# A change to a kernel

A Trainium2 kernel in raw Bass. Each change is traced through the code before it is run; then its result is given, and at the end why.

## The inputs

From the reference program:

~~~python
kernel_name = 'mk_metaformer_d1_conv_nchw384_r4_bbacc4'
~~~

The reference program's inputs, by name, type and shape:

~~~text
x: float32 [4, 96, 56, 56]
L0_conv_xl: float32 [1]
L0_conv_qkv_w: float32 [288, 96]
L0_conv_proj_w: float32 [96, 96]
L0_conv_proj_b: float32 [96]
L0_ffn_gate_w: float32 [96, 4]
L0_ffn_gate_b: float32 [4]
L0_ffn_w1: float32 [4, 96, 384]
L0_ffn_b1: float32 [4, 384]
L0_ffn_w2: float32 [4, 384, 96]
L0_ffn_b2: float32 [4, 96]
~~~

## The kernel

This version passes the check below. Parts that the changes do not touch are left out, as marked.

~~~python
from contextlib import ExitStack
import numpy as np
import concourse.bass as bass
from concourse import mybir
F32 = mybir.dt.float32
F16 = mybir.dt.float16
I32 = mybir.dt.int32
ALU = mybir.AluOpType
ACT = mybir.ActivationFunctionType
AX = mybir.AxisListType
B, C, H, W = 4, 96, 56, 56
SP = 8
G = H // SP
GP = G + 2
N = G * G
K9 = 3 * GP
PT = 2 * W
TU = SP * W // PT
UT = TU * PT
T = G * TU
IMG = H * W
TOK = B * IMG
HEADS = 8
HD = C // HEADS
HALF = 64
ZONE = 32
GROUPS = HEADS * ZONE // 128
E = 4
HID = 4 * C
CH = HID // 128
CB = C + 1
WS = 64.0
BANK = 512
NEG = -1.0e30
AW = GP * GP + GP
CE = C + E
XC = CE + 1
XR = C + G
NLOG = K9 + E
HALF_T = (0, 16, T)
SLOTS = G * E
ALL = B * SLOTS
FW = UT + 128 - PT
NTMP = 4
def constants():
# ... lines 46 to 54 left out
    table = np.concatenate([np.eye(128), centre, onehot, zone, below, rank], axis=1)
    inner = np.zeros((GP, GP))
    inner[1:-1, 1:-1] = 1.0
    row = np.concatenate([inner.reshape(-1), np.zeros(AW - GP * GP)])[None]
    cells = ((np.arange(IMG) % W) // SP)[None, :] == np.arange(G)[:, None]
# ... lines 60 to 67 stand in the diff
        def sem(name):
            return ctx.enter_context(nc.semaphore(name))
        tab = sb("tab", [128, table.shape[1]])
# ... lines 71 to 74 left out
        ident = cut(128)
# ... lines 76 to 79 left out
        zeros = sb("zeros", [PT, XC])
# ... lines 81 to 91 left out
        b2_st = sb("b2_st", [1, E * C])
        b2_hl = sb("b2_hl", [128, E * C], F16)
        b2_low = sb("b2_low", [1, E * C], F16)
        xt = sb("xt", [PT, B, T, XC])
        xch = sb("xch", [XR, IMG])
# ... lines 97 to 100 left out
        cellw = sb("cellw", [PT, T, G])
        st2 = sb("st2", [PT, T, 6])
        mom2 = sb("mom2", [PT, 5, T])
        rstd2 = sb("rstd2", [PT, T])
        mr = sb("mr", [PT, T])
# ... lines 106 to 108 left out
        sfw = sb("sfw", [XR, G, NLOG])
# ... lines 110 to 128 left out
        xs = sb("xs", [PT, T, C])
        x16 = sb("x16", [PT, T, 2, C], F16)
        xhl = sb("xhl", [CB, 2, 2, IMG], F16)
        gl = sb("gl", [PT, 2, T, E])
        gs = sb("gs", [PT, 3, T])
# ... lines 134 to 140 stand in the diff
        w1_st = stage[0:CB, 0:E * HID]
        w2_st = stage[:, E * HID:E * HID + E * CH * C]
        ps = ctx.enter_context(nc.psum_tensor("ps", [128, 8, BANK], F32))
        names = """
# ... lines 145 to 151 stand in the diff
            side_done side_act side_dve z_done hh_ready h_ready hl_ready y_done y_read sum_done
            norm1_step norm2_step attn_step gate_step weights_step""".split()
        S = {n: sem(n) for n in names}
        Y, SIDE = 6, 7
# ... lines 156 to 187 stand in the diff
            return "side_" + READER[v[1]]
        def reads_up_to(v):
            return sum(reader_of(u) == reader_of(v) for u, _ in visits[0:number[v] + 1])
# ... lines 191 to 196 stand in the diff
        def half_tiles(k):
            return HALF_T[k], HALF_T[k + 1]
        def project_rows(k):
            return (range(0, 5), range(5, G))[k]
        @block.sync
        def _(sp):
            def load_tokens(b):
                for part, t0, t1 in (("a", 0, T // 2), ("b", T // 2, T)):
                    sp.dma_start(xt[:, b, t0:t1, :], xtok[:, b, t0:t1, :]).then_inc(S[f"x{part}_in{b}"], 16)
            def load_channels(b):
# ... lines 207 to 223 stand in the diff
                                 rows_of(b, r)[:, :, 0:C]).then_inc(S["out_stored"], 16)
            sp.wait_ge(S["out_stored"], B * G * 16)
        @block.gpsimd
# ... lines 227 to 238 stand in the diff
                pool.wait_ge(S["aff_ready"], b + 1)
                pool.tensor_tensor(affr[:], aff[:], rstd1[:].unsqueeze(2).to_broadcast([PT, T, K9]), ALU.mult
                                   ).then_inc(S["affr_ready"], 1)
# ... lines 242 to 245 left out
            def tokens_low(b, r):
                pool.wait_ge(S["xs_ready"], b * G + r + 1)
                pool.wait_ge(S["xhi_ready"], b * G + r + 1)
                rows = slice(r * TU, (r + 1) * TU)
                pool.tensor_tensor(x16[:, rows, 1, :], xs[:, rows, :], x16[:, rows, 0, :], ALU.subtract
                                   ).then_inc(S["xlo_ready"], 1)
            def add_expert(i):
                b, slot = divmod(i, SLOTS)
                rows = rows_of(b, slot // E)[:, :, 0:C]
                pool.wait_ge(S["y_read"], i + 1)
                if i > 0:
# ... lines 257 to 290 stand in the diff
            def split_weights():
                act.wait_ge(S["weights_in"], 64)
                act.activation(w1_hi[:], w1_st, ACT.Copy, scale=WS).then_inc(S["w_hi"], 1)
                act.activation(w2_hi[:].rearrange("p a c -> p (a c)"), w2_st, ACT.Copy, scale=WS
                               ).then_inc(S["w_hi"], 1)
                act.activation(b2_hl[0:1, :], b2_st[:], ACT.Copy, scale=WS).then_inc(S["w_hi"], 1)
            def cells_centred(b):
                bank = opened((b, "CEN", 0))
                for i in range(3):
                    ins = act.copy(sfw[0:C, :, i * GP:(i + 1) * GP],
                                   bank[0:C, i * GP:(i + G) * GP].rearrange("p (r j) -> p r j", j=GP))
                ins.then_inc(S["side_act"], 1)
# ... lines 303 to 325 left out
            def heads_turned(b):
                bank = opened((b, "HET", 0))
                act.copy(aoT[0:C, 0:GP * GP].rearrange("p (i j) -> p i j", j=GP)[:, 1:G + 1, 1:G + 1],
                         bank[0:C, 0:N].rearrange("p (i j) -> p i j", j=G)).then_inc(S["side_act"], 1)
            def projected(b, k):
                rows = project_rows(k)
                bank = opened((b, "PRO", k))
                units = slice(rows[0], rows[-1] + 1)
                act.copy(so[0:ZONE, units, :], bank[0:ZONE, 0:len(rows) * CE].rearrange("p (n c) -> p n c", c=CE)
# ... lines 335 to 352 stand in the diff
                bank = opened((b, "TRN", r))
                if r == 0 and b >= 2:
                    act.wait_ge(S["z_done"], (b - 1) * SLOTS)
                act.copy(xhl[0:C, b % 2, :, r * UT:(r + 1) * UT],
                         bank[0:C, 0:UT].bitcast(F16).rearrange("p (h n) -> p h n", h=2)).then_inc(S["side_act"], 1)
# ... lines 358 to 360 left out
            def side_read(v):
                b, kind, k = v
                if kind == "CEN":
                    cells_centred(b)
                elif kind == "AFT":
                    affinities_turned(b, k)
                elif kind == "SUPT":
                    super_turned(b)
                elif kind == "PRT":
                    probabilities_turned(b)
                elif kind == "HET":
                    heads_turned(b)
                elif kind == "PRO":
                    projected(b, k)
                elif kind == "TRN":
                    tokens_turned(b, k)
            def hidden_high(i):
# ... lines 378 to 387 stand in the diff
                    act.wait_ge(S["weights_set"], 1)
# ... lines 389 to 395 stand in the diff
            split_weights()
            affinities_turned(0, 0)
# ... lines 398 to 401 left out
            attention_exponentials(0)
            probabilities_turned(0)
# ... lines 404 to 445 stand in the diff
                def __init__(self, name):
                    self.sem, self.n = S[name], 0
                def mark(self, ins):
                    ins.then_inc(self.sem, 1)
# ... lines 450 to 471 left out
            def variance(s, st, m, eps):
                s.mark(dve.tensor_tensor(m[:, 0, :], st[:, :, 1], st[:, :, 4], ALU.subtract))
                s.link(dve.tensor_tensor(m[:, 1, :], st[:, :, 2], st[:, :, 5], ALU.add))
                s.mark(dve.scalar_tensor_tensor(out=m[:, 2, :], in0=m[:, 0, :], scalar=0.25, in1=m[:, 0, :],
                                                op0=ALU.mult, op1=ALU.mult))
# ... lines 477 to 487 stand in the diff
            def deviation_begin(b):
                dve.wait_ge(S["affr_ready"], b)
                n1.settle()
                variance(n1, st1, mom1, 1e-6).then_inc(S["var_ready"], 1)
# ... lines 492 to 500 stand in the diff
                                  ALU.mult).then_inc(S["cell_ready"], 1)
            def cells_summed(b):
                bank = opened((b, "SF", 0))
                dve.tensor_copy(sg[:].rearrange("p (i j) -> p i j", j=GP)[:, 1:G + 1, 1:G + 1],
                                bank[0:C, 0:N].rearrange("p (i j) -> p i j", j=G)).then_inc(S["side_dve"], 1)
            def logits(b, k):
                t0, t1 = half_tiles(k)
                if b > 0 and k == 0:
                    dve.wait_ge(S["aff_hi"], 2 * b)
                    dve.wait_ge(S["aff_lo"], b)
                    dve.wait_ge(S["affr_ready"], b)
                z = opened((b, "LOG", k))[0:PT, 0:(t1 - t0) * NLOG].rearrange("p (t n) -> p t n", n=NLOG)
                n1.mark(dve.tensor_tensor(aff[:, t0:t1, :], z[:, :, 0:K9], per_token(rc[:, t0:t1], K9), ALU.mult))
                dve.tensor_copy(xt[:, b, t0:t1, C:CE], z[:, :, K9:NLOG]).then_inc(S["side_dve"], 1)
            def affinity_peaks():
                n1.settle()
                n1.mark(dve.tensor_reduce(affs[:, 0, :], aff[:], AX.X, ALU.max))
# ... lines 518 to 531 left out
                dve.tensor_tensor(affr[:], aff[:], per_token(rstd1[:], K9), ALU.mult).then_inc(S["affr_ready"], 1)
# ... lines 533 to 580 left out
            def pixel_statistics(b, r):
                dve.wait_ge(S["side_dve"], reads_up_to((b, "PIX", r)))
                for t in range(r * TU, (r + 1) * TU):
                    ins = dve.bn_stats(st2[:, t, :], xt[:, b, t, 0:C])
                n2.mark(ins)
# ... lines 586 to 589 left out
            def pixel_deviation(b):
                if b > 0:
                    dve.wait_ge(S["xs_ready"], b * G)
# ... lines 593 to 598 stand in the diff
                g = gl[:, b % 2, :, :]
                if b >= 2:
                    dve.wait_ge(S["y_read"], (b - 1) * SLOTS)
                n2.settle()
                gt.link(dve.tensor_tensor(g, xt[:, b, :, C:CE], over_experts(rstd2[:]), ALU.mult))
                gt.link(dve.tensor_tensor(g, g, gate_bb[0:PT, :].unsqueeze(1).to_broadcast([PT, T, E]), ALU.add))
                gt.link(dve.tensor_reduce(gs[:, 0, :], g, AX.X, ALU.max))
                dve.tensor_tensor(g, g, over_experts(gs[:, 0, :]), ALU.subtract).then_inc(S["gate_shifted"], 1)
            pair = gc[:].rearrange("p t (e j) -> p t e j", e=E)
            def gate_probabilities(b):
                g = gl[:, b % 2, :, :]
                dve.wait_ge(S["gate_exp"], b + 1)
                gt.link(dve.tensor_reduce(gs[:, 1, :], g, AX.X, ALU.add))
                gt.link(dve.reciprocal(gs[:, 1, :], gs[:, 1, :]))
                gt.link(dve.tensor_tensor(g, g, over_experts(gs[:, 1, :]), ALU.mult))
            def gate_pairs(b):
# ... lines 615 to 618 left out
            def gate_ranks(b):
# ... lines 620 to 622 left out
            def gate_chosen(b):
# ... lines 624 to 644 left out
            def side_read(v):
# ... lines 646 to 664 left out
            def low_part(i):
                dve.wait_ge(S["h_ready"], i + 1)
# ... lines 667 to 673 stand in the diff
                r, e = divmod(slot, E)
                dve.wait_ge(S["y_done"], i + 1)
# ... lines 676 to 679 left out
                dve.tensor_tensor(tmp[:, i % NTMP, :, :],
                                  ps[0:PT, Y, 0:TU * C].rearrange("p (t c) -> p t c", c=C),
                                  gl[:, b % 2, r * TU:(r + 1) * TU, e].unsqueeze(2).to_broadcast([PT, TU, C]),
                                  ALU.mult).then_inc(S["y_read"], 1)
            dve.memset(zeros[:], 0.0).then_inc(S["zeros_set"], 1)
            dve.memset(sg[:], 0.0).then_inc(S["zeros_set"], 1)
            dve.memset(b2_hl[:], 0.0).then_inc(S["zeros_set"], 1)
# ... lines 687 to 693 stand in the diff
            dve.tensor_copy(gate_c[:], ps[0:C, 0, 0:E]).then_inc(S["gatew_set"], 1)
            dve.wait_ge(S["gatew_set"], 1)
            dve.tensor_copy(sfw[0:C, :, K9:NLOG], gate_c[:].unsqueeze(1).to_broadcast([C, G, E])
                            ).then_inc(S["gatew_set"], 1)
            dve.wait_ge(S["gatew_done"], 2)
            dve.tensor_copy(wproj_sb[:, C:CE], ps[0:CB, 1, 0:E]).then_inc(S["gatew_set"], 1)
# ... lines 700 to 702 left out
            affinity_peaks()
            affinity_shift()
            affinity_sums(0)
# ... lines 706 to 777 stand in the diff
                u = before_in_bank(v)
# ... lines 779 to 816 stand in the diff
                o = bank((b, "AFT", k))
                for j in range(min(2, G - 2 * k) * TU):
                    ins = pe.transpose(o[0:3 * ZONE, j * PT // 2:(j + 1) * PT // 2].bitcast(F16),
                                       aff16[:, 2 * k * TU + j, :], ident16[0:PT, 0:PT])
                ins.then_inc(S["side_done"], 1)
# ... lines 822 to 837 left out
            def scores(b):
                pe.wait_ge(S["side_dve"], reads_up_to((b, "QKV", 0)))
                o = bank((b, "SCO", 0))
                for g in range(GROUPS):
                    for h in range(4):
                        ins = pe.matmul(o[g * HALF:(g + 1) * HALF, h * N:(h + 1) * N], qm[:, g, h, :], kk[:, g, :],
# ... lines 844 to 863 left out
            def project(b, k):
# ... lines 865 to 867 left out
                for n, r in enumerate(project_rows(k)):
                    ins = pe.matmul(o[0:ZONE, n * CE:(n + 1) * CE], aoT[:, r * GP:r * GP + ZONE], wproj_sb[:],
                                    start=True, stop=True)
                ins.then_inc(S["side_done"], 1)
            def pixels(b, r):
# ... lines 873 to 877 left out
                for j in range(TU):
                    c0 = r * UT + j * PT
                    ins = pe.matmul(o[0:PT, j * CE:(j + 1) * CE], affT[:, c0:c0 + PT], so[:, r, :], start=True,
                                    stop=True)
                ins.then_inc(S["side_done"], 1)
            def turn_tokens(b, r):
                pe.wait_ge(S["xhi_ready"], b * G + r + 1)
                pe.wait_ge(S["xlo_ready"], b * G + r + 1)
                o = bank((b, "TRN", r))
                for half in range(2):
                    for j in range(TU):
                        c0 = (half * UT + j * PT) // 2
# ... lines 890 to 905 stand in the diff
                    turn_super(b)
                elif kind == "SUPT":
# ... lines 908 to 924 left out
            def first_layer(i):
                b, slot = divmod(i, SLOTS)
                r, e = divmod(slot, E)
                if e == 0:
                    pe.wait_ge(S["side_act"], reads_up_to((b, "TRN", r)))
                if i >= 2:
                    pe.wait_ge(S["h_ready"], i - 1)
                for c in range(CH):
                    w0 = e * HID + c * 128
                    for n, (ww, half) in enumerate(((w1_hi, 0), (w1_hi, 1), (w1_lo, 0))):
                        ins = pe.matmul(ps[:, CH * (i % 2) + c, 0:UT], ww[:, w0:w0 + 128],
                                        xhl[:, b % 2, half, r * UT:(r + 1) * UT], start=(n == 0), stop=(n == 2))
                ins.then_inc(S["z_done"], 1)
            def second_layer(i):
# ... lines 939 to 942 left out
                pe.matmul(y, ones16[:], b2_hl[:, e * C:(e + 1) * C].unsqueeze(1).to_broadcast([128, TU, C]),
                          start=True, stop=False, skip_group_check=True)
                pe.wait_ge(S["hh_ready"], i + 1)
# ... lines 946 to 952 stand in the diff
                    for c in range(CH):
                        ins = pe.matmul(y[:, j, :], hl[:, i % 2, c, j * PT:j * PT + 128], w2_hi[:, e * CH + c, :],
                                        start=False, stop=(j == TU - 1 and c == CH - 1), skip_group_check=True)
                ins.then_inc(S["y_done"], 1)
            pe.wait_ge(S["tab_in"], 16)
            pe.wait_ge(S["gatew_in"], 32)
            pe.matmul(ps[0:C, 0, 0:E], centring, gate_st[:], start=True, stop=True).then_inc(S["gatew_done"], 1)
            pe.wait_ge(S["zeros_set"], 3)
# ... lines 961 to 986 stand in the diff
    import concourse.bacc as bacc
# ... lines 988 to 994 stand in the diff
    wqkv = np.concatenate([wqk.reshape(C, -1), wqkv[:, 2].reshape(C, C)], axis=1)
    arrays = {
        "x": lay(np.asarray(x).transpose(1, 0, 2, 3).reshape(C, TOK)),
        "xtok": lay(np.concatenate([np.asarray(x).reshape(B, C, T, PT).transpose(3, 0, 2, 1),
                                    np.zeros((PT, B, T, XC - C), np.float32)], axis=3)),
        "table": table,
# ... lines 1001 to 1006 stand in the diff
        "projx": lay(np.concatenate([np.asarray(L0_conv_proj_w), np.asarray(L0_conv_proj_b)[:, None]], axis=1)),
        "gate_w": lay(L0_ffn_gate_w),
# ... lines 1009 to 1021 left out
~~~

## The check

Each version is built for the chip and then run in the instruction-level simulator with its race detector on. The run must end, and the outputs must be finite and agree with the reference within bounds. A version can fail by a data race, a semaphore race, a deadlock, NaN or inf, wrong values, a read of memory that it has not written, or a refusal by the build. The simulator fills memory that was never written with NaN and refuses most reads of bytes that still belong to an earlier tile.

## Change 1, to the kernel above

~~~diff
--- before.py
+++ after.py
@@ -60,8 +60,10 @@
     col = np.tile(np.arange(GP), 3)
     near = np.where(np.abs(col[None] - (np.arange(G) + 1)[:, None]) <= 1, 0.0, NEG)
     near = np.tile(np.concatenate([near, np.zeros((G, E))], axis=1), (1, G))
-    return (table.astype(np.float32), row.astype(np.float32), cells.astype(np.float32), near.astype(np.float32))
-def build(nc, x, xtok, table, inner, cells, near, wqkv, wproj, bproj, projx, gate_w, gate_b, w1, b1, w2, b2, out):
+    ones = np.tile(np.concatenate([np.ones(IMG), np.zeros(IMG)]), 2)[None]
+    return (table.astype(np.float32), row.astype(np.float32), cells.astype(np.float32), near.astype(np.float32),
+            ones.astype(np.float16))
+def build(nc, x, xtok, table, inner, cells, near, ones, wqkv, wproj, bproj, projx, gate_w, gate_b, w1, b1, w2, b2, out):
     with ExitStack() as ctx:
         def sb(name, shape, dt=F32):
             return ctx.enter_context(nc.sbuf_tensor(name, shape, dt))
@@ -134,7 +136,7 @@
         gc = sb("gc", [PT, T, E * E])
         ga = sb("ga", [PT, 2, T, E])
         h32 = sb("h32", [128, 2, CH, UT])
-        hh = sb("hh", [128, 2, CH, FW], F16)
+        hh = sb("hh", [128, 3, CH, FW], F16)
         hl = sb("hl", [128, 2, CH, FW], F16)
         tmp = sb("tmp", [PT, NTMP, TU, C])
         stage = h32[:].rearrange("p i c n -> p (i c n)")
@@ -145,7 +147,7 @@
             tab_in small_in gatew_in weights_in near_in cells_in xa_in0 xa_in1 xa_in2 xa_in3
             xb_in0 xb_in1 xb_in2 xb_in3
             xch_in b2_moved out_stored
-            zeros_set pool_set ident16_set gatew_done gatew_set w_hi weights_set
+            ones_in zeros_set pool_set ident16_set gatew_done gatew_set w_hi weights_set
             var_ready rstd_ready cell_ready shifted exp_ready aff_ready affr_ready
             aff_hi aff_lo prob_ready so_hi so_mid norm_ready xs_ready xhi_ready xlo_ready
             gate_shifted gate_exp gate_ready
@@ -156,32 +158,40 @@
         READER = {"SF": "dve", "CEN": "act", "LOG": "dve", "SFT": "dve", "AFT": "act", "SUP": "dve", "SUPT": "act",
                   "QKV": "dve", "SCO": "dve", "PRT": "act", "HEA": "dve", "HET": "act", "PRO": "dve", "PIX": "dve",
                   "TRN": "act"}
-        FIRST = ([("SF", 0), ("CEN", 0), ("LOG", 0), ("LOG", 1), ("SFT", 0), ("AFT", 0), ("SUP", 0), ("AFT", 1),
-                  ("SUPT", 0), ("AFT", 2), ("QKV", 0), ("AFT", 3), ("SCO", 0), ("PRT", 0), ("HEA", 0), ("HET", 0),
-                  ("PRO", 0), ("PRO", 1)] + [("PIX", r) for r in range(G)] + [("TRN", 0)])
-        NEXT = {(0, 0): ("SF", 0), (1, 0): ("CEN", 0), (2, 0): ("LOG", 0), (2, 1): ("LOG", 1), (8, 0): ("SFT", 0),
-                (9, 0): ("SUP", 0), (9, 1): ("AFT", 0), (10, 0): ("SUPT", 0), (10, 1): ("AFT", 1),
-                (11, 0): ("QKV", 0), (11, 1): ("AFT", 2), (12, 0): ("SCO", 0), (12, 1): ("AFT", 3),
-                (14, 0): ("PRT", 0), (15, 0): ("HEA", 0), (16, 0): ("HET", 0), (17, 0): ("PRO", 0),
-                (17, 1): ("PRO", 1), (18, 1): ("PIX", 0), (19, 0): ("PIX", 1), (19, 1): ("PIX", 2),
-                (20, 0): ("PIX", 3), (20, 1): ("PIX", 4), (21, 0): ("PIX", 5), (21, 1): ("PIX", 6),
-                (26, 0): ("TRN", 0)}
-        SAME = {(0, 1): ("TRN", 1), (3, 0): ("TRN", 2), (4, 0): ("TRN", 3), (5, 0): ("TRN", 4), (13, 0): ("TRN", 5),
-                (16, 1): ("TRN", 6)}
-        assert not set(NEXT) & set(SAME)
+        BEFORE = ([(0, "SF", 0), (0, "CEN", 0), (0, "LOG", 0), (0, "LOG", 1), (0, "SFT", 0), (0, "AFT", 0),
+                   (0, "SUP", 0), (0, "AFT", 1), (0, "SUPT", 0), (0, "AFT", 2), (0, "QKV", 0), (0, "AFT", 3),
+                   (0, "SCO", 0), (0, "PRT", 0), (0, "HEA", 0), (0, "HET", 0), (0, "PRO", 0), (0, "PRO", 1)]
+                  + [(0, "PIX", r) for r in range(G)] + [(1, "SF", 0), (1, "CEN", 0), (0, "TRN", 0)])
+        BETWEEN = [(0, "TRN", 1), (1, "LOG", 0), (1, "LOG", 1)]
+        TABLE = {(0, 0): (0, "TRN", 2), (1, 0): (0, "TRN", 3), (2, 0): (0, "TRN", 4),
+                 (4, 0): (1, "SFT", 0, 0, 4), (4, 1): (1, "SFT", 0, 1, 4), (5, 0): (1, "SFT", 0, 2, 4),
+                 (5, 1): (1, "SFT", 0, 3, 4), (6, 0): (1, "SUP", 0), (6, 1): (1, "AFT", 0), (7, 0): (1, "SUPT", 0),
+                 (7, 1): (1, "AFT", 1), (8, 0): (1, "QKV", 0), (8, 1): (1, "AFT", 2), (9, 0): (1, "SCO", 0),
+                 (9, 1): (1, "AFT", 3), (10, 0): (0, "TRN", 5), (11, 0): (1, "PRT", 0), (11, 1): (0, "TRN", 6),
+                 (12, 0): (1, "HEA", 0), (13, 0): (1, "HET", 0), (14, 0): (1, "PRO", 0), (14, 1): (1, "PRO", 1),
+                 (15, 1): (1, "PIX", 0), (16, 0): (1, "PIX", 1), (17, 0): (1, "PIX", 2), (18, 0): (1, "PIX", 3),
+                 (19, 0): (1, "PIX", 4), (20, 0): (1, "PIX", 5), (20, 1): (1, "PIX", 6),
+                 (21, 0): (2, "SF", 0, 0, 4), (21, 1): (2, "SF", 0, 1, 4), (22, 0): (2, "SF", 0, 2, 4),
+                 (22, 1): (2, "SF", 0, 3, 4), (23, 0): (2, "CEN", 0), (24, 0): (1, "TRN", 0),
+                 (24, 1): (2, "LOG", 0, 0, 2), (25, 0): (2, "LOG", 0, 1, 2), (25, 1): (2, "LOG", 1, 0, 2),
+                 (26, 0): (2, "LOG", 1, 1, 2), (27, 0): (1, "TRN", 1)}
         def side_at(b, slot, half):
-            if (slot, half) in SAME:
-                return (b,) + SAME[slot, half]
-            if (slot, half) in NEXT and b + 1 < B:
-                return (b + 1,) + NEXT[slot, half]
-            return None
+            entry = TABLE.get((slot, half))
+            if entry is None or b + entry[0] >= B:
+                return None
+            part, parts = entry[3:5] or (0, 1)
+            return (b + entry[0], entry[1], entry[2]), part, parts
+        def read_at(b, slot, half):
+            entry = side_at(b, slot, half)
+            return entry[0] if entry and entry[1] == entry[2] - 1 else None
         ROTATE = (SIDE, Y, 5)
-        visits = [((0,) + v, ROTATE[n % 3]) for n, v in enumerate(FIRST)]
+        visits = [(v, ROTATE[n % 3]) for n, v in enumerate(BEFORE)]
+        visits += [(v, ROTATE[n % 2]) for n, v in enumerate(BETWEEN)]
         for b in range(B):
             for slot in range(SLOTS):
                 for half in range(2):
-                    if side_at(b, slot, half):
-                        visits.append((side_at(b, slot, half), SIDE))
+                    if read_at(b, slot, half):
+                        visits.append((read_at(b, slot, half), SIDE))
         number = {v: n for n, (v, _) in enumerate(visits)}
         bank_of = {v: bank for v, bank in visits}
         def reader_of(v):
@@ -191,6 +201,8 @@
         def before_in_bank(v):
             same = [u for u, bank in visits[0:number[v]] if bank == bank_of[v]]
             return same[-1] if same else None
+        def last_before_slots(bank):
+            return [u for u, where in visits[0:len(BEFORE)] if where == bank][-1]
         block = ctx.enter_context(nc.Block())
         def rows_of(b, r):
             return xt[:, b, r * TU:(r + 1) * TU, :]
@@ -207,17 +219,20 @@
                 sp.dma_start(xch[0:C, :], x[:, b * IMG:(b + 1) * IMG]).then_inc(S["xch_in"], 16)
             load_tokens(0)
             load_channels(0)
+            sp.wait_ge(S["xch_in"], 16)
             load_tokens(1)
             sp.wait_ge(S["pool_set"], 3)
             sp.dma_start(aoT[C:CB, :], inner).then_inc(S["near_in"], 16)
+            sp.wait_ge(S["side_done"], number[(0, "LOG", 1)] + 1)
+            load_channels(1)
             load_tokens(2)
             load_tokens(3)
             sp.wait_ge(S["weights_set"], 1)
             sp.dma_start(b2_hl[1:2, :], b2_low[:]).then_inc(S["b2_moved"], 16)
             for b in range(B):
-                if b + 1 < B:
-                    sp.wait_ge(S["side_done"], number[(b, "LOG", 1)] + 1)
-                    load_channels(b + 1)
+                if b + 2 < B:
+                    sp.wait_ge(S["side_done"], number[(b + 1, "LOG", 1)] + 1)
+                    load_channels(b + 2)
                 for r in range(G):
                     sp.wait_ge(S["sum_done"], b * SLOTS + (r + 1) * E)
                     sp.dma_start(out[b * IMG + r * UT:b * IMG + (r + 1) * UT, :].rearrange("(t p) c -> p t c", p=PT),
@@ -227,12 +242,11 @@
         def _(pool):
             for n, (what, value) in enumerate((
                     (minus_half[:], -0.5), (aff16[:], 0.0), (aoT[:], 0.0), (vT[:], 1.0), (qm[:], 0.0), (ones16[:], 1.0),
-                    (hh[:, :, :, UT:FW], 0.0), (hl[:, :, :, UT:FW], 0.0), (xhl[C:CB, :, 0, :], 1.0),
-                    (xhl[C:CB, :, 1, :], 0.0))):
+                    (hh[:, :, :, UT:FW], 0.0), (hl[:, :, :, UT:FW], 0.0))):
                 pool.memset(what, value).then_inc(S["pool_set"], 1)
                 pool.wait_ge(S["pool_set"], n + 1)
             def deviation(b):
-                pool.wait_ge(S["var_ready"], b)
+                pool.wait_ge(S["var_ready"], b - 1)
                 pool.tensor_tensor(rstd1[:], mom1[:, 3, :], minus_half[:].to_broadcast([PT, T]), ALU.pow
                                    ).then_inc(S["rstd_ready"], 1)
             def affinities_scaled(b):
@@ -257,34 +271,34 @@
                     pool.wait_ge(S["sum_done"], i)
                 pool.tensor_tensor(rows, rows, tmp[:, i % NTMP, :, :], ALU.add).then_inc(S["sum_done"], 1)
             affinities_low(0)
-            deviation(1)
             for r in range(G):
                 tokens_low(0, r)
             for i in range(ALL):
                 b, slot = divmod(i, SLOTS)
                 add_expert(i)
                 if b + 1 < B:
-                    if slot == 6:
+                    if slot == 2:
                         affinities_scaled(b + 1)
-                    if slot == 7:
+                    if slot == 4:
                         affinities_low(b + 1)
-                    if slot in (24, 25, 26):
-                        for r in range(2 * (slot - 24), 2 * (slot - 24) + 2):
-                            tokens_low(b + 1, r)
+                    if 22 <= slot <= 27:
+                        tokens_low(b + 1, slot - 22)
                     if slot == 27:
                         tokens_low(b + 1, G - 1)
-                if b + 2 < B and slot == 16:
+                if b + 2 < B and slot == 14:
                     deviation(b + 2)
         @block.scalar
         def _(act):
             for dst, src, name in (
                     (tab[:], table, "tab_in"), (gate_st[:], gate_w, "gatew_in"), (projx_sb[:], projx, "gatew_in"),
+                    (sfw[C:XR, :, :].rearrange("p r n -> p (r n)"), near, "cells_in"), (xch[C:XR, :], cells, "cells_in"),
                     (wproj_sb[0:C, 0:C], wproj, "small_in"), (wproj_sb[C:CB, 0:C], bproj, "small_in"),
                     (wqkv_sb[:], wqkv, "small_in"), (gate_bb[:], gate_b.to_broadcast([128, E]), "small_in"),
-                    (sfw[C:XR, :, :].rearrange("p r n -> p (r n)"), near, "near_in"), (xch[C:XR, :], cells, "cells_in"),
-                    (w1_st[0:C, :], w1, "weights_in"), (w1_st[C:CB, :], b1, "weights_in"), (w2_st, w2, "weights_in"),
-                    (b2_st[:], b2, "weights_in")):
+                    (xhl[C:CB, :, :, :].rearrange("p i h n -> p (i h n)"), ones, "ones_in")):
                 act.dma_start(dst, src).then_inc(S[name], 16)
+            act.wait_ge(S["xch_in"], 16)
+            for dst, src in ((w1_st[0:C, :], w1), (w1_st[C:CB, :], b1), (w2_st, w2), (b2_st[:], b2)):
+                act.dma_start(dst, src).then_inc(S["weights_in"], 16)
             def opened(v):
                 act.wait_ge(S["side_done"], number[v] + 1)
                 return ps[:, bank_of[v], :]
@@ -335,18 +349,11 @@
                          ).then_inc(S["so_hi"], 1)
                 act.wait_ge(S["so_hi"], 2 * b + k + 1)
                 act.copy(so[ZONE:2 * ZONE, units, :], so[0:ZONE, units, :]).then_inc(S["so_mid"], 1)
-            def normalise(b, r):
-                if r == 0:
-                    act.wait_ge(S["norm_ready"], b + 1)
-                    if b > 0:
-                        act.wait_ge(S["xlo_ready"], b * G)
-                        act.wait_ge(S["side_done"], number[(b - 1, "TRN", G - 1)] + 1)
-                for t in range(r * TU, (r + 1) * TU):
-                    ins = act.activation(xs[:, t, :], xt[:, b, t, 0:C], ACT.Identity, bias=mr[:, t:t + 1],
-                                         scale=rstd2[:, t:t + 1])
-                ins.then_inc(S["xs_ready"], 1)
             def tokens_high(b, r):
                 act.wait_ge(S["xs_ready"], b * G + r + 1)
+                if r == 0 and b > 0:
+                    act.wait_ge(S["xlo_ready"], b * G)
+                    act.wait_ge(S["side_done"], number[(b - 1, "TRN", G - 1)] + 1)
                 rows = slice(r * TU, (r + 1) * TU)
                 act.copy(x16[:, rows, 0, :], xs[:, rows, :]).then_inc(S["xhi_ready"], 1)
             def tokens_turned(b, r):
@@ -378,10 +385,10 @@
                 z = ps[:, CH * (i % 2):CH * (i % 2) + CH, 0:UT]
                 act.wait_ge(S["z_done"], i + 1)
                 if i == 0:
-                    act.wait_ge(S["pool_set"], 10)
-                if i >= 2:
-                    act.wait_ge(S["y_done"], i - 1)
-                act.activation(hh[:, i % 2, :, 0:UT], z, ACT.Gelu, scale=1.0 / WS).then_inc(S["hh_ready"], 1)
+                    act.wait_ge(S["pool_set"], 8)
+                if i >= 3:
+                    act.wait_ge(S["y_done"], i - 2)
+                act.activation(hh[:, i % 3, :, 0:UT], z, ACT.Gelu, scale=1.0 / WS).then_inc(S["hh_ready"], 1)
             def hidden_full(i):
                 z = ps[:, CH * (i % 2):CH * (i % 2) + CH, 0:UT]
                 if i < 2:
@@ -389,7 +396,7 @@
                 else:
                     act.wait_ge(S["hl_ready"], i - 1)
                 act.activation(h32[:, i % 2, :, :], z, ACT.Gelu, scale=1.0 / WS).then_inc(S["h_ready"], 1)
-            act.wait_ge(S["pool_set"], 10)
+            act.wait_ge(S["pool_set"], 8)
             cells_centred(0)
             affinity_exponentials(0)
             affinities_high(0)
@@ -404,42 +411,39 @@
             heads_turned(0)
             projected(0, 0)
             projected(0, 1)
-            normalise(0, 0)
             tokens_high(0, 0)
+            tokens_high(0, 1)
             gate_exponentials(0)
+            cells_centred(1)
             tokens_turned(0, 0)
-            for r in range(1, G):
-                normalise(0, r)
-                tokens_high(0, r)
             hidden_high(0)
             hidden_full(0)
+            tokens_turned(0, 1)
+            for r in range(2, G):
+                tokens_high(0, r)
+            hidden_high(1)
+            hidden_full(1)
             for i in range(ALL):
                 b, slot = divmod(i, SLOTS)
-                first, second = side_at(b, slot, 0), side_at(b, slot, 1)
-                if first:
-                    side_read(first)
-                if i + 1 < ALL:
-                    hidden_high(i + 1)
-                if second:
-                    side_read(second)
-                if i + 1 < ALL:
-                    hidden_full(i + 1)
+                for half in range(2):
+                    if read_at(b, slot, half) and READER[read_at(b, slot, half)[1]] == "act":
+                        side_read(read_at(b, slot, half))
+                if i + 2 < ALL:
+                    hidden_high(i + 2)
+                    hidden_full(i + 2)
                 if b + 1 < B:
-                    if slot == 4:
+                    if slot == 0:
                         affinity_exponentials(b + 1)
-                    if slot == 6:
+                    if slot == 3:
                         affinities_high(b + 1)
-                    if slot == 12:
+                    if slot == 10:
                         attention_exponentials(b + 1)
-                    if slot in (23, 24, 25):
-                        for r in range(2 * (slot - 23), 2 * (slot - 23) + 2):
-                            normalise(b + 1, r)
-                            tokens_high(b + 1, r)
-                    if slot == 24:
+                    if 22 <= slot <= 27:
+                        tokens_high(b + 1, slot - 22)
+                    if slot == 27:
+                        tokens_high(b + 1, G - 1)
+                    if slot == 23:
                         gate_exponentials(b + 1)
-                    if slot == 26:
-                        normalise(b + 1, G - 1)
-                        tokens_high(b + 1, G - 1)
         @block.vector
         def _(dve):
             class Steps:
@@ -477,11 +481,15 @@
                 s.link(dve.tensor_scalar(m[:, 1, :], m[:, 1, :], 1.0 / C, eps, ALU.mult, ALU.add))
                 return dve.tensor_tensor(m[:, 3, :], m[:, 2, :], m[:, 1, :], ALU.add)
             def statistics(b, t0, t1):
-                dve.wait_ge(S[f"x{'a' if t1 <= T // 2 else 'b'}_in{b}"], 16)
+                for part, first, last in (("a", 0, T // 2), ("b", T // 2, T)):
+                    if t0 < last and t1 > first:
+                        dve.wait_ge(S[f"x{part}_in{b}"], 16)
                 for t in range(t0, t1):
                     ins = dve.bn_stats(st1[:, t, :], xt[:, b, t, 0:C])
                 n1.mark(ins)
-            def deviation_first():
+            def deviation_first(b):
+                if b > 0:
+                    dve.wait_ge(S["affr_ready"], b)
                 n1.settle()
                 n1.link(variance(n1, st1, mom1, 1e-6))
                 newton(n1, rstd1[:], mom1[:, 3, :])
@@ -492,9 +500,9 @@
             def cell_weights(b):
                 if b == 0:
                     dve.wait_ge(S["tab_in"], 16)
-                else:
-                    dve.wait_ge(S["rstd_ready"], b)
-                    dve.wait_ge(S["var_ready"], b)
+                elif b > 1:
+                    dve.wait_ge(S["rstd_ready"], b - 1)
+                    dve.wait_ge(S["var_ready"], b - 1)
                 n1.mark(dve.tensor_tensor(xt[:, b, :, CE], mom1[:, 3, :], rstd1[:], ALU.mult))
                 n1.link(dve.tensor_scalar(rc[:], rstd1[:], float(C) ** -0.5 / (SP * SP), None, ALU.mult))
                 dve.tensor_tensor(cellw[:], per_token(rstd1[:], G), onehot.unsqueeze(1).to_broadcast([PT, T, G]),
@@ -593,6 +601,16 @@
                 newton(n2, rstd2[:], mom2[:, 3, :])
                 dve.scalar_tensor_tensor(out=mr[:], in0=mom2[:, 4, :], scalar=-0.5, in1=rstd2[:], op0=ALU.mult,
                                          op1=ALU.mult).then_inc(S["norm_ready"], 1)
+            def normalise(b, r):
+                if r == 0:
+                    dve.wait_ge(S["norm_ready"], b + 1)
+                    if b > 0:
+                        dve.wait_ge(S["xhi_ready"], b * G)
+                        dve.wait_ge(S["xlo_ready"], b * G)
+                for t in range(r * TU, (r + 1) * TU):
+                    ins = dve.tensor_scalar(xs[:, t, :], xt[:, b, t, 0:C], rstd2[:, t:t + 1], mr[:, t:t + 1], ALU.mult,
+                                            ALU.add)
+                ins.then_inc(S["xs_ready"], 1)
             def over_experts(v):
                 return per_token(v, E)
             def gate_logits(b):
@@ -667,7 +685,7 @@
                 dve.wait_ge(S["hh_ready"], i + 1)
                 if i >= 2:
                     dve.wait_ge(S["y_done"], i - 1)
-                dve.tensor_tensor(hl[:, i % 2, :, 0:UT], h32[:, i % 2, :, :], hh[:, i % 2, :, 0:UT], ALU.subtract
+                dve.tensor_tensor(hl[:, i % 2, :, 0:UT], h32[:, i % 2, :, :], hh[:, i % 3, :, 0:UT], ALU.subtract
                                   ).then_inc(S["hl_ready"], 1)
             def weigh(i):
                 b, slot = divmod(i, SLOTS)
@@ -687,7 +705,7 @@
             dve.wait_ge(S["zeros_set"], 3)
             statistics(0, 0, T // 2)
             statistics(0, T // 2, T)
-            deviation_first()
+            deviation_first(0)
             cell_weights(0)
             dve.tensor_copy(ident16[:], ident).then_inc(S["ident16_set"], 1)
             dve.wait_ge(S["gatew_done"], 1)
@@ -706,72 +724,91 @@
             affinity_weights()
             affinities_scaled_first()
             split_weights()
+            statistics(1, 0, T // 2)
             super_tokens(0)
             super_normalised(0)
-            dve.wait_ge(S["pool_set"], 10)
+            dve.wait_ge(S["pool_set"], 8)
             queries(0)
-            statistics(1, 0, 7)
+            statistics(1, T // 2, 21)
             shift_scores(0)
-            statistics(1, 7, 14)
+            statistics(1, 21, T)
             finish_heads(0)
-            statistics(1, 14, 21)
-            statistics(1, 21, T)
-            deviation_begin(1)
+            deviation_first(1)
             projected(0, 0)
             projected(0, 1)
+            cell_weights(1)
             for r in range(G):
                 add_pixels(0, r)
                 pixel_statistics(0, r)
             pixel_variance(0)
             pixel_deviation(0)
-            dve.wait_ge(S["norm_ready"], 1)
+            normalise(0, 0)
+            normalise(0, 1)
             dve.wait_ge(S["small_in"], 64)
             gate_logits(0)
-            for step in (gate_probabilities, gate_pairs, gate_ranks, gate_chosen, gate_weights):
+            cells_summed(1)
+            gate_probabilities(0)
+            for r in range(2, G):
+                normalise(0, r)
+            for step in (gate_pairs, gate_ranks, gate_chosen, gate_weights):
                 step(0)
-            cell_weights(1)
             low_part(0)
+            logits(1, 0)
+            logits(1, 1)
+            affinity_peaks()
             for i in range(ALL):
                 b, slot = divmod(i, SLOTS)
-                for half in range(2):
-                    if side_at(b, slot, half) and READER[side_at(b, slot, half)[1]] == "dve":
-                        side_read(side_at(b, slot, half))
+                first, second = read_at(b, slot, 0), read_at(b, slot, 1)
+                if first and READER[first[1]] == "dve":
+                    side_read(first)
+                if i + 1 < ALL:
+                    low_part(i + 1)
+                if second and READER[second[1]] == "dve":
+                    side_read(second)
                 if b + 1 < B:
-                    if slot == 3:
-                        affinity_peaks()
-                    if slot == 4:
+                    if slot == 0:
                         affinity_shift()
-                    if slot == 5:
+                    if slot == 1:
                         affinity_sums(b + 1)
-                    if slot == 6:
+                    if slot == 2:
                         affinity_weights()
-                    if slot in (19, 20, 21):
-                        for r in range(2 * (slot - 19), 2 * (slot - 19) + 2):
-                            pixel_statistics(b + 1, r)
-                    if slot == 22:
-                        pixel_statistics(b + 1, G - 1)
+                    if 16 <= slot <= 20:
+                        pixel_statistics(b + 1, slot - 16)
+                    if slot == 20:
+                        pixel_statistics(b + 1, 5)
+                    if slot == 21:
+                        pixel_statistics(b + 1, 6)
                         pixel_variance(b + 1)
                         pixel_deviation(b + 1)
+                        normalise(b + 1, 0)
+                    if slot == 22:
+                        normalise(b + 1, 1)
+                        normalise(b + 1, 2)
+                        gate_logits(b + 1)
                     if slot == 23:
-                        gate_logits(b + 1)
+                        normalise(b + 1, 3)
+                    if slot == 24:
+                        gate_probabilities(b + 1)
+                        normalise(b + 1, 4)
                     if slot == 25:
-                        gate_probabilities(b + 1)
                         gate_pairs(b + 1)
+                        normalise(b + 1, 5)
                     if slot == 26:
                         gate_ranks(b + 1)
+                        normalise(b + 1, 6)
+                    if slot == 27:
                         gate_chosen(b + 1)
-                    if slot == 27:
                         gate_weights(b + 1)
                 if b + 2 < B:
-                    if 9 <= slot <= 15 and slot % 2 == 1:
-                        statistics(b + 2, 7 * (slot // 2 - 4), 7 * (slot // 2 - 3))
-                    if slot == 16:
+                    if 7 <= slot <= 13:
+                        statistics(b + 2, 4 * (slot - 7), 4 * (slot - 6))
+                    if slot == 14:
                         deviation_begin(b + 2)
-                    if slot == 24:
+                    if slot == 19:
                         cell_weights(b + 2)
+                    if slot == 27:
+                        affinity_peaks()
                 weigh(i)
-                if i + 1 < ALL:
-                    low_part(i + 1)
         @block.tensor
         def _(pe):
             def bank(v):
@@ -779,38 +816,53 @@
                 if u is not None:
                     pe.wait_ge(S[reader_of(u)], reads_up_to(u))
                 return ps[:, bank_of[v], :]
-            def sum_cells(b):
-                pe.wait_ge(S["cell_ready"], b + 1)
-                o = bank((b, "SF", 0))
-                for r in range(G):
-                    for j in range(TU):
-                        ins = pe.matmul(o[0:C, r * G:(r + 1) * G], xt[:, b, r * TU + j, 0:C], cellw[:, r * TU + j, :],
-                                        start=(j == 0), stop=(j == TU - 1))
-                ins.then_inc(S["side_done"], 1)
+            def share(n, part, parts):
+                return range(n * part // parts, n * (part + 1) // parts)
+            def sum_cells(b, part, parts):
+                v = (b, "SF", 0)
+                if part == 0:
+                    pe.wait_ge(S["cell_ready"], b + 1)
+                    bank(v)
+                o = ps[:, bank_of[v], :]
+                for t in share(T, part, parts):
+                    r, j = divmod(t, TU)
+                    ins = pe.matmul(o[0:C, r * G:(r + 1) * G], xt[:, b, t, 0:C], cellw[:, t, :], start=(j == 0),
+                                    stop=(j == TU - 1))
+                if part == parts - 1:
+                    ins.then_inc(S["side_done"], 1)
             def centre_cells(b):
                 pe.wait_ge(S["side_dve"], reads_up_to((b, "SF", 0)))
                 o = bank((b, "CEN", 0))
                 pe.matmul(o[0:C, 0:GP * GP], centring, sg[:], start=True, stop=True).then_inc(S["side_done"], 1)
-            def logits(b, k):
+            def logits(b, k, part, parts):
+                v = (b, "LOG", k)
                 t0, t1 = half_tiles(k)
-                if k == 0:
-                    pe.wait_ge(S["side_act"], reads_up_to((b, "CEN", 0)))
-                    pe.wait_ge(S["xch_in"], 16 * (b + 1))
-                o = bank((b, "LOG", k))
-                for t in range(t0, t1):
-                    ins = pe.matmul(o[0:PT, (t - t0) * NLOG:(t - t0 + 1) * NLOG], xch[:, t * PT:(t + 1) * PT],
-                                    sfw[:, t // TU, :], start=True, stop=True)
-                ins.then_inc(S["side_done"], 1)
-            def sum_super(b):
-                pe.wait_ge(S["affr_ready"], b + 1)
-                o = bank((b, "SFT", 0))
-                pe.matmul(o[0:XC, 0:GP * GP], zeros[:], ident[0:PT, 0:GP * GP], start=True, stop=False,
-                          skip_group_check=True)
-                for t in range(T):
+                if part == 0:
+                    if k == 0:
+                        pe.wait_ge(S["side_act"], reads_up_to((b, "CEN", 0)))
+                        pe.wait_ge(S["xch_in"], 16 * (b + 1))
+                    bank(v)
+                o = ps[:, bank_of[v], :]
+                for n in share(t1 - t0, part, parts):
+                    t = t0 + n
+                    ins = pe.matmul(o[0:PT, n * NLOG:(n + 1) * NLOG], xch[:, t * PT:(t + 1) * PT], sfw[:, t // TU, :],
+                                    start=True, stop=True)
+                if part == parts - 1:
+                    ins.then_inc(S["side_done"], 1)
+            def sum_super(b, part, parts):
+                v = (b, "SFT", 0)
+                if part == 0:
+                    pe.wait_ge(S["affr_ready"], b + 1)
+                    o = bank(v)
+                    pe.matmul(o[0:XC, 0:GP * GP], zeros[:], ident[0:PT, 0:GP * GP], start=True, stop=False,
+                              skip_group_check=True)
+                o = ps[:, bank_of[v], :]
+                for t in share(T, part, parts):
                     c0 = t // TU * GP
                     ins = pe.matmul(o[0:XC, c0:c0 + K9], xt[:, b, t, :], affr[:, t, :], start=False,
                                     stop=(t == T - 1), skip_group_check=True)
-                ins.then_inc(S["side_done"], 1)
+                if part == parts - 1:
+                    ins.then_inc(S["side_done"], 1)
             def turn_affinities(b, k):
                 pe.wait_ge(S["aff_hi"], 2 * b + 2)
                 pe.wait_ge(S["aff_lo"], b + 1)
@@ -890,16 +942,16 @@
                         ins = pe.transpose(o[0:C, c0:c0 + PT // 2].bitcast(F16), x16[:, r * TU + j, half, :],
                                            ident16[0:PT, 0:PT])
                 ins.then_inc(S["side_done"], 1)
-            def side(v):
+            def side(v, part=0, parts=1):
                 b, kind, k = v
                 if kind == "SF":
-                    sum_cells(b)
+                    sum_cells(b, part, parts)
                 elif kind == "CEN":
                     centre_cells(b)
                 elif kind == "LOG":
-                    logits(b, k)
+                    logits(b, k, part, parts)
                 elif kind == "SFT":
-                    sum_super(b)
+                    sum_super(b, part, parts)
                 elif kind == "AFT":
                     turn_affinities(b, k)
                 elif kind == "SUP":
@@ -946,7 +998,7 @@
                 for j in range(TU):
                     for c in range(CH):
                         for ww in (w2_hi, w2_lo):
-                            pe.matmul(y[:, j, :], hh[:, i % 2, c, j * PT:j * PT + 128], ww[:, e * CH + c, :],
+                            pe.matmul(y[:, j, :], hh[:, i % 3, c, j * PT:j * PT + 128], ww[:, e * CH + c, :],
                                       start=False, stop=False, skip_group_check=True)
                 pe.wait_ge(S["hl_ready"], i + 1)
                 for j in range(TU):
@@ -961,26 +1013,35 @@
             pe.wait_ge(S["gatew_set"], 1)
             pe.matmul(ps[0:CB, 1, 0:E], projx_sb[:], gate_c[:], start=True, stop=True
                       ).then_inc(S["gatew_done"], 1)
+            side(BEFORE[0])
+            side(BEFORE[1])
             pe.wait_ge(S["gatew_set"], 3)
-            pe.wait_ge(S["near_in"], 32)
-            pe.wait_ge(S["cells_in"], 16)
-            pe.wait_ge(S["small_in"], 64)
-            pe.wait_ge(S["pool_set"], 10)
+            pe.wait_ge(S["cells_in"], 32)
+            pe.wait_ge(S["pool_set"], 8)
             pe.wait_ge(S["ident16_set"], 1)
-            for v in FIRST:
-                side((0,) + v)
+            for v in BEFORE[2:]:
+                if v == (0, "QKV", 0):
+                    pe.wait_ge(S["near_in"], 16)
+                    pe.wait_ge(S["small_in"], 64)
+                side(v)
             pe.wait_ge(S["weights_set"], 1)
             pe.wait_ge(S["b2_moved"], 16)
+            pe.wait_ge(S["ones_in"], 16)
             first_layer(0)
-            pe.wait_ge(S["side_dve"], reads_up_to((0, "PIX", G - 1)))
+            pe.wait_ge(S[reader_of(last_before_slots(5))], reads_up_to(last_before_slots(5)))
+            first_layer(1)
+            for v in BETWEEN:
+                side(v)
+            for v in [u for u in BETWEEN if bank_of[u] == Y]:
+                pe.wait_ge(S[reader_of(v)], reads_up_to(v))
             for i in range(ALL):
                 b, slot = divmod(i, SLOTS)
                 if side_at(b, slot, 0):
-                    side(side_at(b, slot, 0))
-                if i + 1 < ALL:
-                    first_layer(i + 1)
+                    side(*side_at(b, slot, 0))
+                if i + 2 < ALL:
+                    first_layer(i + 2)
                 if side_at(b, slot, 1):
-                    side(side_at(b, slot, 1))
+                    side(*side_at(b, slot, 1))
                 second_layer(i)
 def kernel(x, L0_conv_xl, L0_conv_qkv_w, L0_conv_proj_w, L0_conv_proj_b, L0_ffn_gate_w, L0_ffn_gate_b, L0_ffn_w1,
            L0_ffn_b1, L0_ffn_w2, L0_ffn_b2):
@@ -988,7 +1049,7 @@
     from concourse.bass_utils import run_bass_kernel_spmd
     def lay(a):
         return np.ascontiguousarray(np.asarray(a))
-    table, inner, cells, near = constants()
+    table, inner, cells, near, ones = constants()
     wqkv = np.asarray(L0_conv_qkv_w).reshape(HEADS, 3, HD, C).transpose(3, 1, 0, 2)
     wqk = np.zeros((C, 2, HEADS, ZONE), np.float32)
     wqk[:, :, :, 0:HD] = wqkv[:, 0:2]
@@ -1001,6 +1062,7 @@
         "inner": inner,
         "cells": cells,
         "near": near,
+        "ones": ones,
         "wqkv": lay(wqkv),
         "wproj": lay(np.asarray(L0_conv_proj_w).T),
         "bproj": lay(L0_conv_proj_b).reshape(1, C),
~~~

### Trace

1. The hunks, in order.
 - Constants: adds a `ones` row of 4·IMG fp16, laid out [1..., 0..., 1..., 0...].
 - `hh` grows from 2 to 3 slots, and semaphore `ones_in` is added.
 - FIRST/NEXT/SAME become BEFORE/BETWEEN/TABLE, with split visits.
 - sync: `load_channels` runs one image further ahead.
 - gpsimd: two memsets go, and `deviation` starts at image 2.
 - act: DMAs are reordered, `normalise` is removed, and `hidden_high/full` run two slots ahead.
 - vector: gains `normalise` and `deviation_first(1)`, with a new order.
 - PE: split side jobs, `first_layer(i + 2)`, and `hh[:, i % 3]`.

2. `ones` operand. `xhl` is [CB, 2, 2, IMG] with free order (i, h, n), so row C gets i0h0=1, i0h1=0, i1h0=1, i1h1=0. That equals the two removed memsets. The kernel argument and the array "ones" are both present. F16 to F16 is no cast, so an HWDGE queue is legal. PE waits `ones_in` 16 before `first_layer(0)`, which closes the row's first read.

3. Space. `hh` grows by CH·FW·2 = 3·240·2 = 1440 bytes if PT=112, UT=448, FW=464, CH=3: 3·464·2 = 2784 bytes. The total cannot be formed from the printed lines, and growth is small.

4. Pool memset counts. The list now holds 6+2 = 8, and every `pool_set` 10 became 8. `sp.wait_ge(S["pool_set"], 3)` still covers `aoT`, the third.

5. Semaphore regrouping. `cells_in` gets near and cells: 32, and PE waits 32. `near_in` now only gets `inner`: 16, waited before QKV. `aoT` is read by PRO, later than QKV. `small_in` has four DMAs: 64. `weights_in` has four: 64. All agree.

6. `xch` reload. sync waits `side_done` for (0,"LOG",1), the fourth visit (number 3, value 4), then loads image 1. In the loop, b=0 waits (1,"LOG",1) and loads image 2. PE waits `xch_in` 16·(b+1) for whichever DMA, and each load is issued after the previous was consumed. Is sync stuck, since `load_channels(1)` now precedes `b2_moved`? LOG(0,1) does not need `b2_moved`; no cycle. `act.wait_ge(S["xch_in"], 16)` sits before the weights DMA, and sync also waits it. Can 32 arrive before these 16 waits pass? A ge wait tolerates that here, since sync issues `load_channels(1)` only after its own wait for the first 16.

7. Visit order against PE order. BEFORE has 18 + 7 + 3 = 28 entries, BETWEEN 3. `side` calls follow BEFORE[0], BEFORE[1], BEFORE[2:], BETWEEN. In slots, `read_at` only counts last parts, in (slot, half) order, and PE issues in that order. So `side_done` values match.

8. Split jobs keep one bank open while other visits use SIDE? SFT parts sit at (4,0),(4,1),(5,0),(5,1), with nothing between. SF at (21,0)...(22,1) is contiguous, LOG 0 at (24,1),(25,0), LOG 1 at (25,1),(26,0): contiguous. `sum_super` at part 0 waits `affr_ready`. SF in quarters of T=28: 7 tiles each, and start=(j==0) is per output-column group with r spanning parts. T=G·TU, TU=4: r=1 is tiles 4..7, spanning parts 0 and 1; its `start` at t=4 clears the bank's bits, with later tiles of r=1 following before t=8. Only PE `first_layer` in other banks comes between, so accumulation holds.

9. Bank rotation. BEFORE n%3 over (SIDE=7, Y=6, 5). n=27 (0,TRN,0) gives 27%3=0: SIDE; n=26 (1,CEN,0): 5; n=25 (1,SF,0): Y. Bank 5 belongs to slot-1 `z` (CH·1..5 = banks 3..5). `first_layer(1)` waits the reader of the last bank-5 visit, CEN(1), on `side_act`. `first_layer(0)` uses banks 0..2, which held the gate matmuls at start; DVE copies of those precede `gatew_set` 3, which PE waited.
 BETWEEN: TRN1 in SIDE, LOG0 in Y, LOG1 in SIDE. PE waits the Y reader before the slots. Bank 5 before: SF(0) SIDE, CEN(0) Y, LOG(0,0) 5, fine.

10. Early PE `side(BEFORE[0])` and `side(BEFORE[1])` come before `gatew_set` 3. CEN(0) waits DVE SF(0). On DVE, `tensor_copy(wproj_sb...)` waits `gatew_done` 2, issued by PE before the sides; the left-out lines 700-702 presumably hold `cells_summed` and `logits`. CEN's act reader `cells_centred` writes `sfw[0:C, :, 0:K9]` after `pool_set` 8; no cycle.

11. `first_layer(i)` for i>=2 waits `h_ready` i-1, so `first_layer(2)` in slot 0 waits `h_ready` 1, i.e. `hidden_full(0)`, which is the second and last read of z bank 0..2 (`hidden_high(0)` precedes it on the in-order ScalarE). Act order: high(0), full(0), `tokens_turned(0,1)`, then `tokens_high` r 2.., high(1), full(1).

12. `hidden_full` waits for i>=2 `hl_ready` i-1: `h32[i%2]` consumed by low(i-2). At slot i act runs high(i+2), full(i+2), needing `hl_ready` i+1, given by DVE `low_part(i+1)` in slot i, placed before `weigh(i)` and before the second read. `hidden_high(i+2)`, with `hh` slot (i+2)%3, needs `y_done` i, i.e. second_layer(i-1). All earlier; no cycle from these. DVE `low_part(i+1)` waits `y_done` i: also second_layer(i-1), and `second_layer(i)` waits `hl_ready` i+1, given at slot i-1.

13. Is the DVE/act/PE startup cyclic? PE BEFORE: ... PIX 0..6, SF(1), CEN(1), TRN(0,0). SF(1) needs `cell_ready` 2: DVE `cell_weights(1)` after `projected(0, 1)`, before `add_pixels`. CEN(1) waits `side_dve` for SF(1): `cells_summed(1)` after `gate_logits(0)`. `gate_logits` needs nothing of act. Then `gate_probabilities(0)` waits `gate_exp` 1: act issues `gate_exponentials(0)` after `tokens_high(0, 0)` and `(0, 1)`, which need `xs_ready` 2: `normalise(0,0..1)` done. Then act `cells_centred(1)` waits CEN(1): fine.
 Act `tokens_turned(0,0)` needs TRN(0,0), which needs `xhi_ready` 1 and `xlo_ready` 1: fine. `hidden_high(0)` needs `first_layer(0)`. `tokens_turned(0,1)` needs PE's TRN(0,1), after `first_layer(1)`.

14. `first_layer(1)`: slot 1 has r=0, e=1; no new TRN. `xhl` for r=0 suffices. PE BETWEEN TRN1 needs xhi 2, xlo 2: given. LOG(1,0) needs `cells_centred(1)` read and `xch_in` 32. Its bank Y predecessor is SF(1), read. LOG(1,1) in SIDE follows TRN(0,1), read by act after full(0). DVE: `gate_weights`, `low_part(0)`, `logits(1,0)`, `logits(1,1)`, `affinity_peaks`. `logits(1,0)` waits `aff_hi` 2, `aff_lo` 1, `affr_ready` 1. Act issues high(0)... early. No cycle.

15. In `logits(1, ·)`, DVE writes `xt[:, 1, t0:t1, C:CE]` and `aff`. Readers of `aff` for image 0 are covered by `aff_hi`/`aff_lo`/`affr_ready`. `rc` is overwritten by `cell_weights(1)` after `logits(0,1)`, whose marked read `affinity_peaks` settles in between (anti-dependency). But `rc` read in `logits(1,0)` is a same-engine read after write; `n1.link`'s content is left out, and a chain of settling steps follows it. For images b>=1, cell_weights writes `rc` by link.

16. Slot-loop TRN timing: image 0's TRN 2 at (0,0), 3 at (1,0), 4 at (2,0), 5 at (10,0), 6 at (11,1). Slot r·4 starts with `first_layer`, now issued two slots early: `first_layer(i+2)` with r=2 at i+2=8, slot 6; r=1 at slot 2; r=5 is slot 20 issued at slot 18; all after. r=0 of image 1 is `first_layer(28)` issued in slot 26; TRN(1,0) is at (24,0). r=1 of image 1 is `first_layer(32)` at slot 4; (1,TRN,1) at (27,0). For TABLE rows with part 0 at b=3: `b + entry[0] >= B` drops image 4; (0,TRN,...) stay.

17. PE TRN(0,2) at slot 0 needs `xhi_ready` 3: act does `tokens_high(0, 2..)` before high(1). Needs `xs_ready` 7 from DVE before `low_part(0)`: fine. `tokens_low` on Pool runs all r before experts.

18. `xhl` overwrite. `tokens_turned` for r==0 and b>=2 waits `z_done` (b-1)·28, where the double buffer b%2 was read by image b-2, i.e. `first_layer` up to (b-1)·28. At b=2, in slot 24 of image 1, satisfied.

19. Affinity stage for image b+1: DVE `affinity_peaks` at slot 27 of b-1, `affinity_shift` slot 0, `affinity_sums` 1, `affinity_weights` 2. Act `affinity_exponentials(b + 1)` at slot 0 after high(2), full(2). full(2) needs `hl_ready` 1 (low 0): done. `affinity_sums` on DVE slot 1 waits `exp_ready`, with `low_part(2)` ahead of it. Act slot 0 supplies both: no cycle. Pool `affinities_scaled` at slot 2, after `add_expert(2)`, needs `aff_ready`, given by `affinity_weights` on DVE slot 2 before `weigh(2)`. Pool therefore waits `y_read` 3 first. PE SFT(1) at slot 4 needs `affr_ready`: Pool after `add_expert(2)`, needing y_done 3. Fine.
 Act `affinities_high(1)` at slot 3 needs `aff_ready`; fine. Pool `affinities_low` at slot 4, after `add_expert(4)`, which needs `weigh(4)` and so `second_layer(4)`. PE (6,1) AFT waits `aff_lo`. Fine.

20. `rstd1` and `mom1` single-buffered. `deviation_first(1)` on DVE writes `rstd1` after waiting `affr_ready` 1; image 0's `affr` was made by DVE itself. For b=2, `deviation_begin(2)` at slot 14 of image 0 waits `affr_ready` 2 (Pool read of `rstd1` for image 1 done). It then increments `var_ready` to 1; Pool `deviation(2)` waits `b - 1` = 1. `cell_weights(2)` waits `rstd_ready` 1 and `var_ready` 1. Does `deviation_first` increment either? The printed part shows no such increment, and the original counts began at `deviation(1)` with value 1, so they shift by one.
 Image 1's `cell_weights` has written `xt[:, 1, :, CE]` and `cellw`. `cellw` is read by SF(1) before `cell_weights(2)` at slot 19. `statistics(b+2, ...)` at slots 7..13 writes `st1`, whose prior reader is variance, settled there by `s.link`. Tiles 4·0..4·7=28 are complete.

21. `st1` in startup: `statistics(1, 0, T // 2)` is placed after `deviation_first(0)`, fine. Range 14..21 waits `xb_in1`; the new part loop handles it.

22. Does moving SF(1) early conflict with `sg`? `cells_summed(1)` on DVE overwrites `sg`, read by CEN(0) on PE. It waits only `opened((1,"SF",0))`, whose `side_done` exceeds CEN(0)'s in PE order, and matmuls complete in order as the Trainium skill's tensor page states. `sfw`: `cells_centred(1)` overwrites after CEN(1), past LOG(0). For image 2, CEN(2) at slot 23 follows LOG(1). Fine.

23. `xt[..., C:CE]` conflict: `logits(1)` writes gate columns before image 1's SFT reads them; LOG(2) at slots 25/26 writes image 2's. Each image has own columns. But `aff` for image 2 written in `logits(2,0)` at slot 25 waits `aff_hi` 4, `aff_lo` 2, `affr_ready` 2: done by slot 4-ish.

24. `normalise` moved to DVE. Removed waits: act's `norm_ready`, `xlo_ready` b·G and the TRN one. The DVE version waits `norm_ready` b+1, `xhi_ready` b·G and `xlo_ready` b·G, covering `xs` readers on act and Pool. `tokens_high` keeps the two `x16` waits. `tensor_scalar` takes [PT,1] fp32 pointers, legal; all tiles start at partition 0. `pixel_deviation` still waits `xs_ready` b·G before overwriting `rstd2`/`mr`. `xt` read: `add_pixels` writes are covered by the `side_dve` wait in `pixel_statistics`.

25. Can gate waits hang? `gate_logits` for b>=2 waits `y_read` (b-1)·28: at image 1's slot 22 for b+1=2, 28: fine. It is a DVE self-wait already met. Act `gate_exponentials(b+1)` at slot 23; act also has `tokens_high(b+1, 0)` at slot 22, needing `normalise(·,0)` at slot 21. DVE `gate_probabilities` at slot 24 waits `gate_exp`, which act issues in slot 23 after full(i+2=25), needing `hl_ready` 24 from low(23). Good. Pool `tokens_low(b+1, slot-22)` at slot 22 comes after `add_expert(22)`.
 PE TRN(1,0) at (24,0) needs Pool `tokens_low(1,0)`, after `y_read` 23: fine. TRN(1,1) at (27,0) needs xlo r=1 at slot 23. TRN(1,2) at slot 0 of image 1 needs r=2 at slot 24.

26. Side reads placed on act before high(i+2): reads of (i,0) and (i,1). PE order is side(i,0), first(i+2), side(i,1), second(i). Act waiting (i,1) needs PE past first(i+2), which waits `h_ready` i+1 = full(i), run in act slot i-2. Good. Side (i,1) of PE may need a DVE read of (i,0): DVE does it before `low_part(i+1)`, which waits `h_ready` i+2 = full(i+1), act slot i-1. Good.
 AFT at (6,1) follows SUP at (6,0), read by DVE. (9,1) AFT follows SCO, whose DVE reader may wait for nothing later. (7,0) SUPT then needs `super_normalised`; its lines are left out.

27. PRT at (11,0) needs probabilities: act `attention_exponentials` at slot 10, after high(12), full(12). PE QKV at (8,0), SCO (9,0). DVE's SCO read at slot 9. HEA at (12,0) needs `probabilities_turned` in act slot 11, and TRN(0,6) at (11,1) waits that read. TRN(0,6) feeds `first_layer(24)` at slot 22. Good. PIX 0..6 reads finish at (20,1); `pixel_statistics` for 0..4 at slots 16..20, then 5, 6: PIX 4 read at 19, PIX 5 at (20,0), PIX 6 at (20,1), each before its statistics. PIX 0 needs `so` from PRO (14,·), fine.

28. `tmp` and `sum_done`: unchanged. sync `out` per row waits `sum_done`, fine. `hh` tail columns UT:FW: the memset covers all three slots through `hh[:, :, :, UT:FW]`. `stage` aliases `h32`; `hidden_full` for i<2 waits as in `act.wait_ge(S["weights_set"], 1)`.

29. Weighing. No fault emerged. The riskiest access is `first_layer(1)` into bank 5, closed by `pe.wait_ge(S[reader_of(last_before_slots(5))], ...)`; residual doubt rests on hidden link and settle lines, such as `mr`/`rstd2` read by `normalise` on the same engine, closed by `dve.wait_ge(S["norm_ready"], b + 1)`. The forecast is a pass.

Verdict before the run: it passes the check (chance of passing: 77 in 100).

### Result

The version deadlocked.

~~~text
DeadlockException: Deadlock detected!
simulate(): machine quiescent with 40 timeline(s) still parked — deadlock:
  core 0 I-1931: parked on SemWait { wait: SyncWait { sync_type: semaphore, id: 135, ant_name: Some("so_hi"), wait_mode: sem_ge_imm, wait_value: Some(3), wait_reg: None }, receive_overhead_ns: 11 }
  core 0 I-216: parked on SemWait { wait: SyncWait { sync_type: semaphore, id: 152, ant_name: Some("y_read"), wait_mode: sem_ge_imm, wait_value: Some(15), wait_reg: None }, receive_overhead_ns: 8 }
  core 0 I-4473: parked on SemWait { wait: SyncWait { sync_type: semaphore, id: 146, ant_name: Some("side_dve"), wait_mode: sem_ge_imm, wait_value: Some(26), wait_reg: None }, receive_overhead_ns: 29 }
~~~

## Trying a fix

The message prints three of 40 parked timelines. `so_hi` 3 is image 1's first PRO count, `2 * b + k + 1`. `side_dve` 26 is `reads_up_to` of that PRO: 20 DVE reads before the slots, then SFT, SUP, QKV, SCO, HEA, PRO 0; PE waits for it in `bank` before PRO 1 at (14,1). `y_read` 15 is Pool's `add_expert(14)`. The waiter on 3 is likely DVE's left-out `projected(1, 0)`, ahead of `weigh(14)`. ScalarE must raise `so_hi` in `projected`, but READER names "dve" for PRO, and the change added the filter `== "act"` to ScalarE's slot loop. The startup calls supply only 2. ScalarE must again take every completed visit; its `side_read` passes over foreign kinds. Renaming PRO's reader would break DVE's filter and the counts.

~~~diff
--- before.py
+++ after.py
@@ -427,5 +427,5 @@
                 b, slot = divmod(i, SLOTS)
                 for half in range(2):
-                    if read_at(b, slot, half) and READER[read_at(b, slot, half)[1]] == "act":
+                    if read_at(b, slot, half):
                         side_read(read_at(b, slot, half))
                 if i + 2 < ALL:
~~~

ScalarE now runs `projected(1, 0)` and `projected(1, 1)` in slot 14, raising `so_hi` to 3 and 4. PE reaches PRO 1 after `first_layer(16)`, whose `h_ready` 15 comes from ScalarE's slot 12, so no new cycle appears. No count or buffer size changes. DVE's own filter stays right. The remaining risk is a race or deadlock after slot 14 that the first stop hid, or one resting on left-out waits; the printed waits for later slots recount cleanly. Chance of passing: 83 in 100.

The patched version passed the check.

The run confirms that unfiltered ScalarE side reads end the deadlock, and no further fault appeared; the patched version was not run on a chip. It is a cure: the missing work and its increments return, and no wait is written anew; those inside ScalarE's `projected` come back with it. Nothing the change set out to do is given up, and VectorE's own filter was right. That `projected(1, 0)` on VectorE was parked on `so_hi` rests on left-out lines, as its "likely" says.

## Why change 1 failed

The rule is the code's own: a wait needs its increment, from whichever engine owes it. `READER` names the engine whose read frees the bank, not each engine with work on the visit. Before the change, ScalarE's slot loop called `side_read` for every visit, and kinds its handler does not list fell through. A chip would hang too, since no other printed line supplies the increment (not run).

The trace in hindsight. Step 27 went wrong: "PIX 0 needs `so` from PRO (14,·), fine." It assumed that something fills `so` in the slots and did not ask which engine. Step 26 likewise treated the ScalarE side reads as complete and never tested the new filter against the `READER` table; step 1's list of the ScalarE changes had already left the filter out.

Together with the new filter, three printed pieces decide it: `"PRO": "dve"` in `READER`, `elif kind == "PRO":` followed by `projected(b, k)` in the ScalarE `side_read`, and `.then_inc(S["so_hi"], 1)` inside that `projected`. The patched version leaves all three as they were.

Four smaller errors. Step 3 first gives 1440 bytes with 240 for `FW`; `FW` is 464 and the growth is 2784 bytes, as it then says. Step 12 credits `hl_ready` i+1 to `low_part(i+1)` in slot i; `low_part(i)`, in slot i-1, brings the count to i+1, so the wait is met even earlier. Step 16 puts `first_layer(32)` at slot 4 of image 1; i + 2 = 32 gives i = 30, slot 2. Step 8 says only `first_layer` runs between the parts of a split job, but `second_layer` does as well, in bank `Y`, so the conclusion stands.

To carry over. When a dispatch loop gains a filter on which engine reads an item, list every kind that engine's handler serves, and check that each one with increments or writes still passes the filter, including kinds that two engines share.
